# A change to a kernel

A Trainium2 kernel in raw Bass. Each change is traced through the code before it is run; then its result is given, and at the end why.

## The inputs

From the reference program:

~~~python
kernel_name = 'mk_perceiver_d1_seqx_r8_a9fd08'
~~~

The reference program's inputs, by name, type and shape:

~~~text
x: float32 [16, 64, 128]
ctx_1024: float32 [16, 1601, 128]
mask_BxSxS2_if1: int32 [16, 64, 1601]
L0_xattn_Wq: float32 [128, 128]
L0_xattn_bq: float32 [128]
L0_xattn_Wk: float32 [128, 128]
L0_xattn_bk: float32 [128]
L0_xattn_Wv: float32 [128, 128]
L0_xattn_bv: float32 [128]
L0_xattn_Wo: float32 [128, 128]
L0_xattn_bo: float32 [128]
L0_attn_Wq: float32 [1024, 128]
L0_attn_Wk: float32 [1024, 128]
L0_attn_Wv: float32 [1024, 128]
L0_attn_Wo: float32 [128, 1024]
L0_attn_rel_bias: float32 [32, 16]
L0_ffn_router_w: float32 [128, 8]
L0_ffn_router_b: float32 [8]
L0_ffn_w1: float32 [8, 128, 512]
L0_ffn_b1: float32 [8, 512]
L0_ffn_w2: float32 [8, 512, 128]
L0_ffn_b2: float32 [8, 128]
~~~

## The kernel

This version passes the check below. Parts that the changes do not touch are left out, as marked.

~~~python
from contextlib import ExitStack
import concourse.bass as bass
from concourse import mybir
F32 = mybir.dt.float32
F32R = mybir.dt.float32r
BF16 = mybir.dt.bfloat16
I32 = mybir.dt.int32
U32 = mybir.dt.uint32
ALU = mybir.AluOpType
ACT = mybir.ActivationFunctionType
AX = mybir.AxisListType
P = 128
B, SQ, D, SK = 16, 64, 128, 1601
NH, DK = 16, 8
NG = 4
KS = 96
NT = -(-SK // P)
TAIL = SK - (NT - 1) * P
SKP = SK + SK % 2
CH = 4
CW = [512, 512, 512, TAIL]
# ... lines 22 to 37 left out
def cross_attention(nc, io, keep):
    ou, xall, cst, ones = keep.ou, keep.x, keep.constants, keep.ones
    ctxb, ctail, mraw = keep.context, keep.tail, keep.mask_raw
    with ExitStack() as ctx:
        def sb(name, shape, dt=F32):
            return ctx.enter_context(nc.sbuf_tensor(name, shape, dt))
        def sem(name):
            return ctx.enter_context(nc.semaphore(name))
        kst = [sb(f"key_stack{i}", [KS + 2, NG, SKP], F32R) for i in range(2)]
        vx = sb("values", [P, 2, NT, 2 * P])
        st_hi = sb("keys_hi", [P, SK], F32R)
        st_lo = sb("keys_lo", [P, SK], F32R)
        ctxT = sb("context_T", [P, 2, 512])
        probs = sb("probs", [P, 2, 1024])
        q1 = [sb(f"q_pass1_{i}", [KS, 1024], F32R) for i in range(2)]
        q2 = [sb(f"q_pass2_{i}", [KS + 2, 1024], F32R) for i in range(2)]
        qr = sb("q_roles", [P, NG, TOK])
        a1 = [sb(f"mark_pass1_{i}", [P, SK], BF16) for i in range(2)]
        a2 = [sb(f"mark_pass2_{i}", [SQ, SK], BF16) for i in range(2)]
        sjunk = sb("masked_scores_junk", [P, 2, 512], BF16)
        mx = sb("chunk_max", [P, 2, NJ, CH])
        mxr = sb("row_max", [P, NJ])
        asum = sb("mark_sum", [P, 2])
        flr = sb("max_floor", [P, 2])
        negm = sb("neg_max", [P, NJ])
        mh = sb("neg_max_hi_lo", [P, 2 * NJ])
        mrow = sb("neg_max_rows", [2 * NJ, 2, P])
        flag = sb("any_masked", [1, 2], I32)
        xn = sb("x_normed", [P, NTT, D])
        ajunk = xn[:, :, :].rearrange("p t d -> p (t d)").bitcast(BF16)[:, 0:SK]
        xnT = sb("x_normed_T", [P, TOK])
        bst = sb("ln_stats", [P, NTT, 6])
        bag = sb("ln_mean_var", [P, NTT, 2])
        rstd = sb("ln_rstd", [P, NTT])
        ident = cst[:, 0:P]
        bd = cst[0:KS, P:P + NG]
        eps = cst[:, P + NG:P + NG + 1]
        wq = sb("w_q", [P, P])
        wqr = sb("w_q_roles", [P, NG, 3, 32])
        wk = sb("w_k", [P, P])
        wv = sb("w_v", [P, P])
        bqr = sb("b_q_roles", [KS, NG])
        bk = sb("b_k", [P, 1])
        mrhs = sb("mark_rhs", [SQ, 3, 8, SQ], BF16)
        warm = sb("warm", [P, 2])
        s2 = [ctx.enter_context(nc.psum_tensor(f"scores{i}", [P, 1024], F32)) for i in range(2)]
        s1 = [ctx.enter_context(nc.psum_tensor(f"scores_rows{i}", [P, 512], F32)) for i in range(2)]
        po = ctx.enter_context(nc.psum_tensor("out_acc", [P, 512], F32))
        pc = ctx.enter_context(nc.psum_tensor("chunk", [P, 512], F32))
        const_landed = sem("const_landed")
        x_landed = sem("x_landed")
        w_landed = sem("w_landed")
        kvw_landed = sem("kvw_landed")
        ctx_landed = [sem(f"ctx_landed{i}") for i in range(2)]
        mask_landed = sem("mask_landed")
        mark_ready = sem("mark_ready")
        mark2_ready = sem("mark2_ready")
        q1_ready = sem("q1_ready")
        q2_ready = sem("q2_ready")
        reloc_landed = [sem(f"reloc_landed{i}") for i in range(2)]
        negmax_landed = sem("negmax_landed")
        tp_ready = sem("tp_ready")
        ctxT_copied = sem("ctxT_copied")
        kproj_ready = sem("kproj_ready")
        khi_ready = sem("khi_ready")
        klo_ready = sem("klo_ready")
        vproj_ready = sem("vproj_ready")
        v_copied = sem("v_copied")
        unit_ready = sem("unit_ready")
        unit_done = sem("unit_done")
        marksum_ready = sem("marksum_ready")
        max_chain = sem("max_chain")
        negmax_ready = sem("negmax_ready")
        negmax_rows = sem("negmax_rows")
        negmax_copied = sem("negmax_copied")
        scores_ready = sem("scores_ready")
        exp_done = sem("exp_done")
        pv_done = sem("pv_done")
        out_bank_free = sem("out_bank_free")
        init_done = sem("init_done")
        ones_ready = sem("ones_ready")
        dve_seq = sem("dve_seq")
        var_ready = sem("var_ready")
        std_ready = sem("std_ready")
        xn_ready = sem("xn_ready")
        xnT_ready = sem("xnT_ready")
        xnT_copied = sem("xnT_copied")
        qp_ready = sem("qp_ready")
        qr_ready = sem("qr_ready")
        qhi_ready = sem("qhi_ready")
        bq_scaled = sem("bq_scaled")
        pool_passed = sem("pool_passed")
# ... lines 130 to 135 stand in the diff
        def _(sp):
            sp.dma_start(xall[:, :, :], io["x"].rearrange("b s d -> (b s) d").rearrange("(t p) d -> p t d", p=P)).then_inc(x_landed, 16)
            sp.dma_start(cst[:, :], io["constants"]).then_inc(const_landed, 16)
            def load_ctx(b, par):
                src = one(io["ctx"], b)
                if not (isinstance(b, int) and b < 2):
                    sp.wait_ge(tp_ready, CH * (b - 1))
                sp.dma_start(ctxb[:, par, :, :, :].rearrange("p c j d -> p c (j d)"),
                             src[0:3 * 512, :].rearrange("(c p j) d -> p c (j d)", p=P, j=4)).then_inc(ctx_landed[par], 16)
                sp.dma_start(ctail[:, par, :], src[3 * 512:SK, :]).then_inc(ctx_landed[par], 16)
            def load_mask(b):
                if not (isinstance(b, int) and b < 1):
                    sp.wait_ge(mark_ready, b)
                for r in range(2):
                    sp.dma_start(mraw[SQ * r:SQ * r + SQ, :], one(io["mask"], b)).then_inc(mask_landed, 16)
            def relocate(b, par, half, roles=(0, 1, 2)):
                sp.wait_ge(klo_ready, CH * b + 2 * (half + 1))
                lo, hi = (0, 1024) if half == 0 else (1024, SK)
                if half == 0 and not (isinstance(b, int) and b < 2):
                    sp.wait_ge(scores_ready, NT * (b - 2) + 8)
                for role in roles:
                    src = (st_hi, st_lo, st_hi)[role]
                    for g in range(NG):
                        sp.dma_start(kst[par][32 * role:32 * role + 32, g, lo:hi].bitcast(F32),
                                     src[32 * g:32 * g + 32, lo:hi].bitcast(F32)).then_inc(reloc_landed[half], 16)
            def send_negmax(b, par):
                sp.wait_ge(negmax_copied, b + 1)
                sp.wait_ge(q2_ready, b + 1)
                for r in range(2):
                    sp.dma_start(q2[par][KS + r:KS + r + 1, :].rearrange("p (k c) -> p k c", c=P).bitcast(F32),
                                 mrow[NJ * r:NJ * r + NJ, par, :]).then_inc(negmax_landed, 16)
            load_ctx(0, 0)
            sp.dma_start(wk[:, :], io["Wk"]).then_inc(kvw_landed, 16)
            sp.dma_start(wv[:, :], io["Wv"]).then_inc(kvw_landed, 16)
            sp.dma_start(bk[:, :], io["bk"].rearrange("(p a) -> p a", a=1)).then_inc(kvw_landed, 16)
            sp.dma_start(wq[:, :], io["Wq"]).then_inc(w_landed, 16)
            with nc.allow_non_contiguous_dma(reason="a bias of 128 values"):
                for r in range(3):
                    sp.dma_start(bqr[32 * r:32 * r + 32, :], io["bq"].rearrange("(g c) -> c g", c=32)).then_inc(w_landed, 16)
            load_mask(0)
            load_ctx(1, 1)
            relocate(0, 0, 0)
            relocate(0, 0, 1)
            load_mask(1)
            relocate(1, 1, 0, (0, 1))
            send_negmax(0, 0)
            relocate(1, 1, 0, (2,))
            def batch(b, par, chunks, pass1):
                if chunks:
                    load_ctx(b + 2, par)
                    load_mask(b + 2)
                if pass1:
                    relocate(b + 1, 1 - par, 1)
                if chunks:
                    relocate(b + 2, par, 0, (0, 1))
                if pass1:
                    send_negmax(b + 1, 1 - par)
                if chunks:
                    relocate(b + 2, par, 0, (2,))
            with sp.Fori(0, B // 2 - 1) as i:
                batch(2 * i, 0, True, True)
                batch(2 * i + 1, 1, True, True)
            batch(B - 2, 0, False, True)
            sp.wait_ge(tp_ready, CH * B)
            keep.weights.load(sp, io)
            sp.wait_ge(mark_ready, B)
# ... lines 202 to 216 stand in the diff
                    op = pool.tensor_tensor(out[:, :, h, :], qr[0:KS, :, b * SQ:(b + 1) * SQ] if isinstance(b, int)
                                            else qr[0:KS, :, bass.ds(b * SQ, SQ)],
                                            bd[:, h:h + 1].unsqueeze(1).to_broadcast([KS, NG, SQ]), ALU.mult)
                op.then_inc(ready, 1)
            def marks(b, par):
                if not (isinstance(b, int) and b < 2):
                    pool.wait_ge(unit_done, UNITS * (b - 1))
                pool.wait_ge(mask_landed, 32 * (b + 1))
                pool.sem_inc(pool_passed, 1)
                pool.tensor_scalar(a1[par][:, :], mraw[:, :], 0, MARK, ALU.is_le, ALU.mult).then_inc(mark_ready, 1)
            def marks2(b, par):
# ... lines 228 to 234 stand in the diff
            spread(q2[0], 0, q2_ready)
            marks2(0, 0)
            spread(q1[1], 1, q1_ready)
            marks(1, 1)
            spread(q2[1], 1, q2_ready)
            marks2(1, 1)
            def batch(b, par):
                pool.wait_ge(unit_ready, UNITS * (b + 1))
                pool.sem_inc(pool_passed, 1)
                spread(q1[par], b + 2, q1_ready)
                marks(b + 2, par)
                pool.wait_ge(scores_ready, NT * (b + 1))
                pool.sem_inc(pool_passed, 1)
                spread(q2[par], b + 2, q2_ready)
                marks2(b + 2, par)
            with pool.Fori(0, B // 2 - 1) as i:
                batch(2 * i, 0)
                batch(2 * i + 1, 1)
        @block.scalar
        def _(act):
            act.wait_ge(const_landed, 16)
            act.wait_ge(var_ready, 1)
            nc.scalar.activation(rstd[:, :], bag[:, :, 1], ACT.Sqrt, bias=eps).then_inc(std_ready, 1)
            for k in range(2):
                nc.scalar.activation(warm[:, k:k + 1], eps, ACT.Exp).then_inc(exp_done, 1)
            def chunk_copy(b, par, c, step, pc=pc):
                q = CH * b + c
                w = CW[c]
                if step == 0:
                    act.wait_ge(tp_ready, q + 1)
                    if c < 3:
                        nc.scalar.activation(ctxT[:, c % 2, :].rearrange("d (p j) -> d j p", j=4),
                                             pc[:, :].rearrange("d (j p) -> d j p", j=4), ACT.Copy).then_inc(ctxT_copied, 1)
                    else:
                        nc.scalar.activation(ctxT[:, c % 2, 0:w], pc[:, 0:w], ACT.Copy).then_inc(ctxT_copied, 1)
                elif step == 1:
                    act.wait_ge(kproj_ready, q + 1)
                    if not (isinstance(b, int) and b < 1):
                        act.wait_ge(reloc_landed[c // 2], RELOC * b)
                    nc.scalar.activation(st_hi[:, 512 * c:512 * c + w], pc[:, 0:w], ACT.Identity, bias=bk[:, 0:1]).then_inc(khi_ready, 1)
                else:
                    act.wait_ge(vproj_ready, q + 1)
                    if not (isinstance(b, int) and b < 2):
                        act.wait_ge(pv_done, NT * (b - 2) + min(4 * c + 3, NT - 1) + 3)
                    n = 4 if c < 3 else 1
                    r = P if c < 3 else TAIL
                    nc.scalar.activation(vx[0:r, par, 4 * c:4 * c + n, :].rearrange("p t (h e) -> p t h e", e=16)[:, :, :, 0:DK],
                                         pc[0:r, 0:n * P].rearrange("p (t h d) -> p t h d", t=n, d=DK), ACT.Copy).then_inc(v_copied, 1)
            def exp(b, par, t):
                s = NT * b + t
                k = (NT * par + t) % 2
                r = tile_rows(t)
                act.wait_ge(scores_ready, s + 1)
                act.wait_ge(pv_done, s + 1)
                nc.scalar.activation(probs[0:r, k, :], s2[k][0:r, :], ACT.Exp).then_inc(exp_done, 1)
            def mark_sum(b, par):
                act.wait_ge(mark_ready, b + 1)
                nc.scalar.activation(ajunk[:, :], a1[par][:, :], ACT.Identity, accum_out=asum[:, par:par + 1]).then_inc(marksum_ready, 1)
            def query_hi(g):
                act.wait_ge(qp_ready, g + 1)
                nc.scalar.activation(qr[0:KS, g, :].bitcast(F32R), s2[(g + 1) % 2][0:KS, :], ACT.Identity,
# ... lines 296 to 302 stand in the diff
                if c == 2:
                    query_hi(0)
                    query_hi(1)
                for step in (1, 2):
                    for k in (c, c + 1):
                        chunk_copy(0, 0, k, step, (pc, po)[k % 2])
            query_hi(2)
# ... lines 310 to 315 stand in the diff
            def batch(b, par, chunks, pass1):
                for t in range(NT):
                    ahead, c, step = CHUNK_STEPS.get(t - 1, (9, 0, 0))
                    if (ahead == 1 and pass1) or (ahead == 2 and chunks):
                        chunk_copy(b + ahead, (par + ahead) % 2, c, step)
                    exp(b, par, t)
                    if t == 3 and pass1:
                        mark_sum(b + 1, 1 - par)
                if chunks:
                    ahead, c, step = CHUNK_STEPS[NT - 1]
                    chunk_copy(b + ahead, par, c, step)
            with act.Fori(0, B // 2 - 1) as i:
                batch(2 * i, 0, True, True)
                batch(2 * i + 1, 1, True, True)
            batch(B - 2, 0, False, True)
            batch(B - 1, 1, False, False)
        @block.tensor
        def _(pe):
            def turn_tokens():
                for n in range(NTT):
                    pe.wait_ge(xn_ready, n + 1)
                    last = nc.tensor.transpose(s2[0][:, P * n:P * n + P], xn[:, n, :], ident)
                last.then_inc(xnT_ready, 1)
            def query(g):
                pe.wait_ge(xnT_copied, 1)
                if g >= 2:
                    pe.wait_ge(qr_ready, g - 1)
                for n in range(2):
                    last = nc.tensor.matmul(s2[(g + 1) % 2][0:KS, 512 * n:512 * n + 512], wqr[:, g, :, :].rearrange("p r c -> p (r c)"),
                                            xnT[:, 512 * n:512 * n + 512], start=True, stop=True)
                last.then_inc(qp_ready, 1)
            def chunk(b, par, c, step, pc=pc):
                q = CH * b + c
                w = CW[c]
                if step == 0:
                    if c == 0:
                        pe.wait_ge(ctx_landed[par], 16 * (b - par) + 32)
                    if not isinstance(b, int) or b > 0:
                        pe.wait_ge(v_copied, q)
                    elif c >= 2:
                        pe.wait_ge(v_copied, c - 1)
                    for j in range(4 if c < 3 else 1):
                        last = (nc.tensor.transpose(pc[:, P * j:P * j + P], ctxb[:, par, c, j, :], ident) if c < 3 else
                                nc.tensor.transpose(pc[:, 0:TAIL], ctail[:, par, :], ident[0:TAIL, 0:TAIL]))
                    last.then_inc(tp_ready, 1)
                elif step == 1:
                    pe.wait_ge(ctxT_copied, q + 1)
                    nc.tensor.matmul(pc[:, 0:w], wk[:, :], ctxT[:, c % 2, 0:w], start=True, stop=True).then_inc(kproj_ready, 1)
                else:
                    pe.wait_ge(klo_ready, q + 1)
                    for j in range(4 if c < 3 else 1):
# ... lines 367 to 383 stand in the diff
                nc.tensor.transpose(s1[0][0:2 * NJ, 0:P], mh[:, :], ident)
                nc.tensor.matmul(s1[0][0:1, P:P + 1], asum[:, par:par + 1], ones[:, :], start=True, stop=True).then_inc(negmax_rows, 1)
            def score_rows(par, t, p0, p1, first):
                k = (NT * par + t) % 2
                r = tile_rows(t)
                for g in range(NG):
                    last = nc.tensor.matmul(s2[k][0:r, 256 * g:256 * g + 256], kst[par][p0:p1, g, P * t:P * t + r],
                                            q2[par][p0:p1, 256 * g:256 * g + 256], start=first and g % 2 == 0, stop=True,
                                            skip_group_check=True)
                return last
            def mark_scores(par, t):
                k = (NT * par + t) % 2
                r = tile_rows(t)
                for f in range(3):
                    for n in range(2):
                        nc.tensor.matmul(s2[k][0:r, 512 * n:512 * n + 512], a2[par][:, P * t:P * t + r],
                                         mrhs[:, f, :, :].rearrange("p h q -> p (h q)"), start=False, stop=True, skip_group_check=True)
            def scores(b, par, t, masked):
                if t == 0:
                    pe.wait_ge(negmax_landed, 32 * (b + 1))
                pe.wait_ge(exp_done, NT * b + t + 1)
                with pe.If(masked > 0):
                    score_rows(par, t, 0, KS, True)
                    mark_scores(par, t)
                    score_rows(par, t, KS, KS + 2, False).then_inc(scores_ready, 1)
                with pe.Else():
                    score_rows(par, t, 0, KS + 2, True).then_inc(scores_ready, 1)
            def pv(b, par, t, half):
                s = NT * b + t
                k = (NT * par + t) % 2
                r = tile_rows(t)
                if half == 0:
                    pe.wait_ge(exp_done, s + 3)
                    if t == 0:
                        pe.wait_ge(out_bank_free, b + 1)
                for c in range(4):
                    j = 4 * half + c
                    last = nc.tensor.matmul(po[32 * c:32 * c + 32, P * half:P * half + P], vx[0:r, par, t, 32 * j:32 * j + 32],
                                            probs[0:r, k, P * j:P * j + P], start=(t == 0 and half == 0), stop=(t == NT - 1), skip_group_check=True)
                if half == 1:
                    last.then_inc(pv_done, 1)
            pe.wait_ge(const_landed, 16)
# ... lines 426 to 433 stand in the diff
                if c == 2:
                    query(0)
                    query(1)
                for step in (1, 2):
                    for k in (c, c + 1):
                        chunk(0, 0, k, step, (pc, po)[k % 2])
                if c == 0:
# ... lines 441 to 450 stand in the diff
                pe.wait_ge(mark2_ready, b + 1)
                pe.sem_inc(pe_passed, 1)
                masked = pe.value_load(flag[0:1, par:par + 1], min_val=0, max_val=1)
                for t in range(NT):
                    scores(b, par, t, masked)
                    fill = list(range(UNIT_AT[t], UNIT_AT[t] + UNIT_SLOTS[t])) if pass1 else []
                    for half in range(2):
                        if fill:
                            unit(b + 1, 1 - par, fill.pop(0))
                        if t > 0:
                            pv(b, par, t - 1, half)
                    if len(fill) > 1:
                        unit(b + 1, 1 - par, fill.pop(0))
                    ahead, c, step = CHUNK_STEPS.get(t, (9, 0, 0))
                    if (ahead == 1 and pass1) or (ahead == 2 and chunks):
                        chunk(b + ahead, (par + ahead) % 2, c, step)
                    for k in fill:
                        unit(b + 1, 1 - par, k)
                    if t == MAX_SLOT and pass1:
                        max_rows(b + 1, 1 - par)
                pv(b, par, NT - 1, 0)
                pv(b, par, NT - 1, 1)
            with pe.Fori(0, B // 2 - 1) as i:
                batch(2 * i, 0, True, True)
                batch(2 * i + 1, 1, True, True)
            batch(B - 2, 0, False, True)
            batch(B - 1, 1, False, False)
        @block.vector
        def _(dve):
            seq = [0]
            def link(op):
                seq[0] += 1
                op.then_inc(dve_seq, 1)
                dve.wait_ge(dve_seq, seq[0])
            link(nc.vector.memset(vx[:, 0, :, :], 0.0))
            nc.vector.memset(vx[:, 0, :, :].rearrange("p t (h e) -> p (t h) e", e=16)[:, :, DK:DK + 1], 1.0).then_inc(init_done, 1)
            nc.vector.memset(ones[:, :], 1.0)
            nc.vector.memset(sjunk[:, 0, 0:2], 0.0).then_inc(out_bank_free, 1)
            dve.wait_ge(x_landed, 16)
            for n in range(NTT):
                last = nc.vector.bn_stats(bst[:, n, :], xall[:, n, :])
            link(last)
            for n in range(NTT):
                last = nc.vector.bn_aggr(bag[:, n, :], bst[:, n, :])
            last.then_inc(var_ready, 1)
            dve.wait_ge(w_landed, 16 * 4)
            link(nc.vector.tensor_scalar(wq[:, :], wq[:, :], DK ** -0.5, None, ALU.mult))
            for r in range(3):
                nc.vector.tensor_copy(wqr[:, :, r, :], wq[:, :].rearrange("p (g c) -> p g c", c=32))
            nc.vector.tensor_scalar(bqr[:, :], bqr[:, :], DK ** -0.5, None, ALU.mult).then_inc(bq_scaled, 1)
            dve.wait_ge(bq_scaled, 1)
            dve.wait_ge(std_ready, 1)
            dve.wait_ge(var_ready, 1)
            link(nc.vector.reciprocal(rstd[:, :], rstd[:, :]))
            for n in range(NTT):
                nc.vector.tensor_scalar(xn[:, n, :], xall[:, n, :], bag[:, n, 0:1], rstd[:, n:n + 1],
                                        ALU.subtract, ALU.mult).then_inc(xn_ready, 1)
            dve.wait_ge(const_landed, 16)
            for f, w in enumerate((1.0, -1.0, MARK_TO_MASKED)):
                nc.vector.tensor_scalar(mrhs[:, f, :, :], ident[0:SQ, 0:SQ].unsqueeze(1).to_broadcast([SQ, 8, SQ]), w, None, ALU.mult)
            def query_lo(g):
                dve.wait_ge(qhi_ready, g + 1)
                nc.vector.scalar_tensor_tensor(out=qr[64:96, g, :], in0=s2[(g + 1) % 2][64:96, :], scalar=bqr[64:96, g:g + 1],
                                               in1=qr[64:96, g, :], op0=ALU.add, op1=ALU.subtract).then_inc(qr_ready, 1)
            def key_lo(b, c, pc=pc):
                q = CH * b + c
                w = CW[c]
                dve.wait_ge(khi_ready, q + 1)
# ... lines 519 to 531 stand in the diff
                n = 5 * b
                def then(op, k):
                    op.then_inc(max_chain, 1)
                    dve.wait_ge(max_chain, n + k)
                dve.wait_ge(marksum_ready, b + 1)
                nc.vector.tensor_scalar(flr[:, 0:1], asum[:, par:par + 1], 0.0, -3.0e38, ALU.is_equal, ALU.mult).then_inc(max_chain, 1)
                dve.wait_ge(unit_done, UNITS * (b + 1))
                nc.vector.tensor_reduce(mxr[:, :], mx[:, par, :, :], axis=AX.X, op=ALU.max).then_inc(max_chain, 1)
                dve.wait_ge(max_chain, n + 2)
                then(nc.vector.tensor_scalar(flr[:, 1:2], flr[:, 0:1], MASKED, None, ALU.add), 3)
                then(nc.vector.tensor_scalar(negm[:, :], mxr[:, :], flr[:, 1:2], -1.0, ALU.max, ALU.mult), 4)
                then(nc.vector.tensor_copy(mh[:, 0:NJ].bitcast(F32R), negm[:, :]), 5)
                nc.vector.tensor_tensor(mh[:, NJ:2 * NJ].bitcast(F32R), negm[:, :], mh[:, 0:NJ], ALU.subtract).then_inc(negmax_ready, 1)
            def copy_max(b, par):
                dve.wait_ge(negmax_rows, b + 1)
                nc.vector.tensor_copy(mrow[:, par, :], s1[0][0:2 * NJ, 0:P])
                nc.vector.tensor_scalar(flag[0:1, par:par + 1], s1[0][0:1, P:P + 1], 0.0, None, ALU.is_lt).then_inc(negmax_copied, 1)
            key_lo(0, 0, pc)
            key_lo(0, 1, po)
            dve.wait_ge(xnT_ready, 1)
            nc.vector.tensor_copy(xnT[:, :], s2[0][:, :]).then_inc(xnT_copied, 1)
            query_lo(0)
            query_lo(1)
            key_lo(0, 2, pc)
            key_lo(0, 3, po)
            query_lo(2)
            query_lo(3)
            for n in range(9):
# ... lines 560 to 566 stand in the diff
                b = 2 * pair + par
                for t in range(NT):
                    fill = list(range(UNIT_AT[t], UNIT_AT[t] + UNIT_SLOTS[t])) if pass1 else []
                    ahead, c, step = CHUNK_STEPS.get(t - 1, (9, 0, 0))
                    if step == 1 and ((ahead == 1 and pass1) or (ahead == 2 and chunks)):
                        key_lo(b + ahead, c)
                    for k in fill:
                        unit(b + 1, 1 - par, k)
                    if t == MAX_SLOT - 1 and pass1:
                        find_max(b + 1, 1 - par)
                    if t == MAX_SLOT + 1 and pass1:
                        copy_max(b + 1, 1 - par)
                dve.wait_ge(pv_done, NT * (b + 1) + 2)
                nc.vector.tensor_copy(ou[:, pair, :, par, :] if isinstance(b, int) else ou[:, bass.ds(pair, 1), :, par, :].squeeze(1),
                                      po[:, 0:2 * P].rearrange("p (k q) -> p k q", q=SQ)).then_inc(out_bank_free, 1)
            with dve.Fori(0, B // 2 - 1) as i:
                batch(i, 0, True, True)
                batch(i, 1, True, True)
            batch(B // 2 - 1, 0, False, True)
            batch(B // 2 - 1, 1, False, False)
KVH, DH = 4, 64
GA = 4
NE, NHID = 8, 512
HC = NHID // P
NBKT = 32
FAR = -1.0e30
def self_attention(nc, io, keep):
    ou, x, cst, weights = keep.ou, keep.x, keep.constants, keep.weights
    ident = cst[:, 0:P]
    eps = cst[:, P + NG:P + NG + 1]
    with ExitStack() as ctx:
        def sb(name, shape, dt=F32):
            return ctx.enter_context(nc.sbuf_tensor(name, shape, dt))
        def sem(name):
            return ctx.enter_context(nc.semaphore(name))
        pair_sum = sb("w_pair_sums", [P, 2, 3, 2 * P])
        pair_sum_o = sb("w_pair_sums_out", [P, 2, 2 * P])
        wsum = sb("w_group_sums", [P, 4, 2 * P])
        wT = sb("w_attn_T", [P, 4, 2 * P])
        rbm = sb("rel_bias_mean", [NBKT, KVH])
        rel = sb("rel_position_bias", [KVH, 2 * SQ])
        bias_rev = sb("score_bias_reversed", [SQ, KVH, SQ])
        bias = sb("score_bias", [P, KVH, P])
        rd = sb("out_rdenom", [P, 2, 2, 2, 2, 4])
        on = sb("out_norm", [P, NTT, P])
        oT = sb("out_T", [P, 2, 2, P])
        bst = sb("ln_stats_b", [P, NTT, 6])
        bag = sb("ln_aggr_b", [P, NTT, 2])
        rstd = sb("ln_rstd_b", [P, NTT])
        xn = sb("x_normed_b", [P, NTT, D])
        xnT = sb("x_normed_T_b", [P, TOK])
        qT = sb("attn_q_T", [P, KVH, TOK])
        kT = sb("attn_k_T", [P, 2, TOK])
        va = sb("attn_v", [P, NTT, 2 * P])
        sc = sb("attn_scores", [P, NTT, KVH, P])
        ngm = sb("attn_negmax", [P, NTT, KVH])
        pr = sb("attn_exp", [P, NTT, KVH, P])
        pn = sb("attn_probs", [P, 2, KVH, P])
        den = sb("attn_denom", [P, NTT, KVH])
        rden = sb("attn_rdenom", [P, NTT, KVH])
        prT = sb("attn_probs_T", [P, 2, KVH * P])
        aoT = sb("attn_out_T", [P, 2, 2 * P])
        wide = [ctx.enter_context(nc.psum_tensor(f"bank_pair{i}", [P, 1024], F32)) for i in range(2)]
        ps = [None] * 4 + [ctx.enter_context(nc.psum_tensor(f"bank{i}", [P, 512], F32)) for i in range(4, 8)]
        def half_bank(k):
            return wide[k // 2][:, 512 * (k % 2):512 * (k % 2) + 512]
        dve_seq = sem("attn_dve_seq")
        pool_seq = sem("attn_pool_seq")
        rbm_ready = sem("rbm_ready")
        rel_ready = sem("rel_ready")
        rel_copied = sem("rel_copied")
        rev_landed = sem("rev_landed")
        bo_added = sem("bo_added")
        far_set = sem("far_set")
        zeros_set = sem("zeros_set")
        sums_ready = sem("group_sums_ready")
        wT_ready = sem("wT_ready")
        wT_copied = sem("wT_copied")
        bias_ready = sem("bias_ready")
        o_turned = sem("o_turned")
# ... lines 647 to 859 left out
        def _(dve):
# ... lines 861 to 871 left out
            def normalise(m):
                dve.wait_ge(o_turned, m + 1)
                bank = wide[m % 2][:, :].rearrange("p (n a s c e) -> p n a s c e", n=2, a=2, s=2, c=4)
                for n in range(2):
                    for s in range(2):
                        op = nc.vector.reciprocal(rd[:, m % 2, n, s, :, :], bank[:, n, :, s, :, 16 * s + DK])
                link(op)
                for n in range(2):
                    for s in range(2):
                        op = nc.vector.tensor_tensor(on[:, 2 * m + n, :].rearrange("p (a c s d) -> p a c s d", a=2, c=4, s=2)[:, :, :, s, :],
                                                     bank[:, n, :, s, :, 16 * s:16 * s + DK],
                                                     rd[:, m % 2, n, s, :, :].unsqueeze(3).to_broadcast([P, 2, 4, DK]), ALU.mult)
# ... lines 884 to 961 left out
def experts(nc, io, keep):
# ... lines 963 to 965 left out
    with ExitStack() as ctx:
        def sb(name, shape, dt=F32):
            return ctx.enter_context(nc.sbuf_tensor(name, shape, dt))
        def sem(name):
            return ctx.enter_context(nc.semaphore(name))
# ... lines 971 to 1033 left out
        def _(pool):
            pool.iota(iota[:, :], pattern=[[1, NE]], base=0, channel_multiplier=0,
                      allow_small_or_imprecise_dtypes=True).then_inc(iota_ready, 1)
            def split(e, par):
                pool.wait_ge(w1_landed[par], 8 * (e - par) + 16)
                if not (isinstance(e, int) and e < 2):
# ... lines 1040 to 1050 left out
        def _(act):
# ... lines 1052 to 1062 left out
            def relu(e, par):
                for k in range(8):
                    c, th = divmod(k, 2)
                    col = b1[:, HC * e + c:HC * e + c + 1] if isinstance(e, int) else b1[:, bass.ds(HC * e + c, 1)]
                    if k == 0 and not (isinstance(e, int) and e < 2):
# ... lines 1068 to 1077 left out
        def _(pe):
# ... lines 1079 to 1089 left out
            def hidden(e, par):
                pe.wait_ge(w1_split, e + 1)
                for k in range(8):
                    c, th = divmod(k, 2)
                    if not (isinstance(e, int) and 8 * e + k < 4):
# ... lines 1095 to 1100 left out
            def combine(e, par):
                pe.wait_ge(w2_landed[par], 8 * (e - par) + 16)
                pe.wait_ge(h_copied, 8 * e + 8)
                for g in range(2):
                    if not (isinstance(e, int) and e == 0):
# ... lines 1106 to 1130 left out
        def _(dve):
# ... lines 1132 to 1188 left out
            def add(e):
                for g in range(2):
                    dve.wait_ge(y_ready, 2 * e + g + 1)
                    if not (isinstance(e, int) and e == 0):
                        dve.wait_ge(y_added, 2 * e + g)
                    for n in range(4 * g, 4 * g + 4):
                        col = gate[:, n, e:e + 1] if isinstance(e, int) else gate[:, n, bass.ds(e, 1)]
# ... lines 1196 to 1248 left out
def perceiver_program(nc, io):
    keep = Kept()
    with ExitStack() as ctx:
        def sb(name, shape, dt=F32):
            return ctx.enter_context(nc.sbuf_tensor(name, shape, dt))
# ... lines 1254 to 1271 left out
def shape_constants():
# ... lines 1273 to 1275 left out
    for p in range(KS):
        table[p, P + p % 32 // DK] = 1.0
# ... lines 1278 to 1309 left out
~~~

## The check

Each version is built for the chip and then run in the instruction-level simulator with its race detector on. The run must end, and the outputs must be finite and agree with the reference within bounds. A version can fail by a data race, a semaphore race, a deadlock, NaN or inf, wrong values, a read of memory that it has not written, or a refusal by the build. The simulator fills memory that was never written with NaN and refuses most reads of bytes that still belong to an earlier tile. The race detector takes semaphore waits and drains, with what follows from them, as order. Queue order serves between TensorE's matmuls and transposes, except in the row-tile case below; on another engine it does not order a compute instruction's write after an earlier compute instruction's read, whatever the distance. It also counts as data races, when nothing orders them, two engines on one PSUM bank and 32-partition quadrant, reads included; two matmuls from different row tiles of one tiling mode into one bank and quadrant; and two Pool instructions in which different Q7 cores both read or both write the same 16 partitions, the cores being counted from each operand's start partition. A wait on an engine's compute instruction covers its earlier compute instructions. Most reads of SBUF or PSUM bytes last written under another tensor's name are refused, padding included.

## Change 1, to the kernel above

~~~diff
--- before.py
+++ after.py
@@ -130,6 +130,7 @@
         pe_passed = sem("pe_passed")
         dve_passed = sem("dve_passed")
         block = ctx.enter_context(nc.Block())
+        FIRST_BANKS = s1 + [s2[k // 2][:, 512 * (k % 2):512 * (k % 2) + 512] for k in range(4)]
         def one(ap, b):
             return ap[b] if isinstance(b, int) else ap[bass.ds(b, 1)].squeeze(0)
         @block.sync
@@ -202,15 +203,15 @@
             keep.weights.load_rest(sp, io)
         @block.gpsimd
         def _(pool):
-            for k in range(2):
-                pool.memset(kst[k][KS:KS + 2, :, :].bitcast(F32), 1.0).then_inc(ones_ready, 1)
-            pool.wait_ge(ones_ready, 2)
             pool.memset(vx[:, 1, :, :], 0.0).then_inc(ones_ready, 1)
-            pool.wait_ge(ones_ready, 3)
+            pool.wait_ge(ones_ready, 1)
+            pool.memset(vx[:, 1, :, :].rearrange("p t (h e) -> p (t h) e", e=16)[:, :, DK:DK + 1], 1.0).then_inc(init_done, 1)
             for k in range(2):
                 pool.memset(kst[k][0:KS, :, SK:SKP].bitcast(F32), 0.0).then_inc(ones_ready, 1)
-            pool.memset(vx[:, 1, :, :].rearrange("p t (h e) -> p (t h) e", e=16)[:, :, DK:DK + 1], 1.0).then_inc(init_done, 1)
-            pool.wait_ge(ones_ready, 5)
+            pool.wait_ge(ones_ready, 3)
+            def ones_rows(k):
+                pool.memset(kst[k][KS:KS + 2, :, :].bitcast(F32), 1.0).then_inc(ones_ready, 1)
+                pool.wait_ge(ones_ready, 4 + k)
             def spread(dst, b, ready):
                 out = dst[0:KS, :].rearrange("p (g h q) -> p g h q", g=NG, h=4)
                 for h in range(4):
@@ -228,7 +229,10 @@
                 pool.wait_ge(mark_ready, b + 1)
                 pool.sem_inc(pool_passed, 1)
                 pool.tensor_copy(a2[par][:, :], a1[par][0:SQ, :]).then_inc(mark2_ready, 1)
+            ones_rows(0)
             marks(0, 0)
+            pool.wait_ge(mark_ready, 1)
+            ones_rows(1)
             pool.wait_ge(const_landed, 16)
             pool.wait_ge(qr_ready, NG)
             spread(q1[0], 0, q1_ready)
@@ -296,7 +300,7 @@
                                      bias=bqr[:, g:g + 1]).then_inc(qhi_ready, 1)
             act.wait_ge(kvw_landed, 48)
             act.wait_ge(bq_scaled, 1)
-            act.wait_ge(init_done, 2)
+            act.wait_ge(init_done, 1)
             for c in (0, 2):
                 for k in (c, c + 1):
                     chunk_copy(0, 0, k, 0, (pc, po)[k % 2])
@@ -310,6 +314,7 @@
             query_hi(3)
             act.wait_ge(xnT_ready, 1)
             mark_sum(0, 0)
+            act.wait_ge(init_done, 2)
             for c in range(3):
                 for step in range(3):
                     chunk_copy(1, 1, c, step)
@@ -367,17 +372,17 @@
                         r = P if c < 3 else TAIL
                         last = nc.tensor.matmul(pc[0:r, P * j:P * j + P], ctxT[:, c % 2, P * j:P * j + r], wv[:, :], start=True, stop=True)
                     last.then_inc(vproj_ready, 1)
-            def unit(b, par, k):
+            def unit(b, par, k, banks=s1):
                 c, j = divmod(k, NJ)
                 u = UNITS * b + k
                 if k == 0:
                     pe.wait_ge(q1_ready, b + 1)
                 if k in (0, 2 * NJ):
                     pe.wait_ge(reloc_landed[c // 2], RELOC * (b + 1))
-                if not (isinstance(b, int) and u < 2):
-                    pe.wait_ge(unit_done, u - 1)
+                if not (isinstance(b, int) and u < len(banks)):
+                    pe.wait_ge(unit_done, u + 1 - len(banks))
                 w = CW[c] + CW[c] % 2
-                nc.tensor.matmul(s1[k % 2][:, 0:w], q1[par][0:KS, P * j:P * j + P],
+                nc.tensor.matmul(banks[k % len(banks)][:, 0:w], q1[par][0:KS, P * j:P * j + P],
                                  kst[par][0:KS, j // 2, 512 * c:512 * c + w], start=True, stop=True).then_inc(unit_ready, 1)
             def max_rows(b, par):
                 pe.wait_ge(negmax_ready, b + 1)
@@ -426,8 +431,6 @@
             for k in range(2):
                 nc.tensor.transpose(po[:, 0:P], ident, ident).then_inc(pv_done, 1)
             pe.wait_ge(kvw_landed, 48)
-            pe.wait_ge(init_done, 2)
-            pe.wait_ge(ones_ready, 5)
             for c in (0, 2):
                 for k in (c, c + 1):
                     chunk(0, 0, k, 0, (pc, po)[k % 2])
@@ -441,10 +444,13 @@
                     turn_tokens()
             query(2)
             query(3)
+            pe.wait_ge(ones_ready, 3)
             for n in range(9):
                 chunk(1, 1, n // 3, n % 3)
                 for k in range(4 * n, min(4 * n + 4, UNITS)):
-                    unit(0, 0, k)
+                    unit(0, 0, k, FIRST_BANKS)
+            pe.wait_ge(init_done, 2)
+            pe.wait_ge(ones_ready, 5)
             max_rows(0, 0)
             def batch(b, par, chunks, pass1):
                 pe.wait_ge(negmax_copied, b + 1)
@@ -519,13 +525,15 @@
                 nc.vector.scalar_tensor_tensor(out=st_lo[:, 512 * c:512 * c + w], in0=pc[:, 0:w], scalar=bk[:, 0:1],
                                                in1=st_hi[:, 512 * c:512 * c + w].bitcast(F32), op0=ALU.add,
                                                op1=ALU.subtract).then_inc(klo_ready, 1)
-            def unit(b, par, k):
+            def unit(b, par, k, banks=s1):
                 c, j = divmod(k, NJ)
                 if k == 0:
                     dve.wait_ge(mark_ready, b + 1)
                 dve.wait_ge(unit_ready, UNITS * b + k + 1)
                 dve.sem_inc(dve_passed, 1)
-                nc.vector.tensor_tensor_reduce(out=sjunk[:, k % 2, 0:CW[c]], in0=s1[k % 2][:, 0:CW[c]], in1=a1[par][:, 512 * c:512 * c + CW[c]],
+                if banks is not s1 and k >= 2:
+                    dve.wait_ge(unit_done, k - 1)
+                nc.vector.tensor_tensor_reduce(out=sjunk[:, k % 2, 0:CW[c]], in0=banks[k % len(banks)][:, 0:CW[c]], in1=a1[par][:, 512 * c:512 * c + CW[c]],
                                                scale=1.0, scalar=-3.0e38, op0=ALU.add, op1=ALU.max,
                                                accum_out=mx[:, par, j, c:c + 1]).then_inc(unit_done, 1)
             def find_max(b, par):
@@ -560,7 +568,7 @@
                 if n % 3 == 2:
                     key_lo(1, n // 3)
                 for k in range(4 * n, min(4 * n + 4, UNITS)):
-                    unit(0, 0, k)
+                    unit(0, 0, k, FIRST_BANKS)
             find_max(0, 0)
             copy_max(0, 0)
             def batch(pair, par, chunks, pass1):
~~~

### Trace

1. The hunks, in order.
   - Block head: `FIRST_BANKS = s1 + [...]` names six PSUM banks, two from `s1` and four halves of `s2[0]` and `s2[1]`.
   - Pool start: `vx[:, 1]` is zeroed and marked first, then the two `SK:SKP` columns of `kst`. The ones rows 96:98 move into `ones_rows(k)`. `ones_ready` is renumbered.
   - Pool: `ones_rows(0)`, `marks(0, 0)`, a wait on `mark_ready`, `ones_rows(1)`.
   - ACT: `init_done` wait lowered from 2 to 1, and a wait for 2 added before the batch 1 copies.
   - PE `unit`: new `banks` argument, reuse distance `len(banks)`.
   - PE start: waits `init_done` 2 and `ones_ready` 5 move after the first units, and `ones_ready` 3 is added before them.
   - DVE `unit`: reads `banks`, with an own-engine wait on `unit_done`.
   - DVE start: first units pass `FIRST_BANKS`.

2. Bank list. For k = 0..3, `s2[k // 2][:, 512 * (k % 2):512 * (k % 2) + 512]` gives four 512-column fp32 slices of 2 KiB each, one bank each. `banks[...][:, 0:w]` slices a view again with w at most 512. Each matmul stays in one bank. VectorE may read PSUM, and `in1` is in SBUF, so only one tensor input is from PSUM. These operands are legal.

3. Who held `s2` before unit 2? `query(2)` wrote `s2[1]` and `query(3)` wrote `s2[0]`. ACT reads them in `query_hi`, and DVE in `query_lo`, which waits `qhi_ready` and increments `qr_ready`. Unit 0 waits `q1_ready` 1. Pool raises that after `pool.wait_ge(qr_ready, NG)`, so all four `query_lo` are done, and each followed its `query_hi`. The `xnT` copy was closed by `xnT_copied` before `query`. Unit 2 is therefore ordered after every reader of `s2`.

4. Reuse of the six banks on PE. The wait is `unit_done >= u + 1 - 6`. u = 0..5: none. u = 6: value 1, so unit 0 has been read from bank 0. u = 17: value 12, so unit 11 has left bank 5. u = 31: value 26, so unit 25 has left bank 1. With `s1` the expression is u - 1, the old one. `unit(1, ..., 0)` waits 31 and comes after `negmax_copied` 1, which covers all 32 reads and `copy_max`.

5. `s2` handed to scores. `scores(0, 0, 0)` comes after `pe.wait_ge(negmax_copied, b + 1)`. That increment follows `find_max` on DVE, which waited `unit_done` 32. The first `score_rows` per bank uses `start`, so old bits do not matter. `max_rows(0, 0)` writes `s1[0]` after `negmax_ready`, past the same 32. Closed.

6. `sjunk[:, k % 2]`: does unit k's write still follow unit k - 2's? Formerly PE's wait u - 1 carried that through `unit_ready`. Now unit 2 waits `unit_done` 1, unit 16 waits 15, unit 31 waits 30; each covers unit k - 2. Only DVE raises that semaphore. `mx` columns are distinct, and `find_max` waits for 32. The order is complete.

7. Columns 1601:1602. TAIL = 1601 - 1536 = 65, so w = 66 for c = 3 and the unit reads up to 1602. Pool's count is `vx` = 1, `kst[0]` columns = 2, `kst[1]` columns = 3. PE's `pe.wait_ge(ones_ready, 3)` before the units covers both. Units read rows 0:96 only. Rows 96:98 are read by `score_rows`, after `ones_ready` 5.

8. Pool cores. `ones_rows` starts at partition 96, so core 0 writes partitions that core 6 writes in full-height operands. Before `ones_rows(0)`, `ones_ready` 3 covers the earlier memsets, including the strided `vx` one. After it, `ones_ready` 4 is awaited before `marks(0, 0)`. Then `mark_ready` 1 precedes `ones_rows(1)`, and value 5 follows. The strided write of `vx` follows `ones_ready` 1. This agrees with the Trainium skill's GPSIMD page, which says that program order does not order the cores and a completion wait is needed.

9. Does anything wait in a circle? Pool needs `mask_landed` 32 for `marks(0, 0)`, a load without a wait on batch 0. ACT's `init_done` 2 needs only early memsets. In the nine-trip loop, DVE does units 0..7, then `key_lo(1, 0)` at n = 2. PE step 2 of chunk 0 waits for that `klo_ready`, while PE has already issued units 0..7. The last chunk at n = 8 follows units 28..31, issued at n = 7. No cycle.

10. `vx` data. Part 1: ACT writes in `chunk_copy(1, 1, ...)` after `init_done` 2, which needs both increments. PE waits 2 before the first `pv`. Part 0: ACT's first v copy waits `vproj_ready`, behind `klo_ready`, behind DVE work later than its initial memsets. `bq_scaled` 1 also covers them. The data is ordered either way.

11. The semaphore itself. `init_done` has two incrementers: DVE's strided memset of `vx[:, 0]` and Pool's of `vx[:, 1]`. Nothing orders Pool's against DVE's: at that point Pool has waited only on its own `ones_ready`. The old waits were all for 2, the total, so which came first was immaterial. The new `act.wait_ge(init_done, 1)` asks for one of two. Pool's increment can be the one that brings the value to 1, or DVE's can. That is a wait that different increments can meet.

12. Does `act.wait_ge(bq_scaled, 1)`, one line earlier, remove it? DVE raises `bq_scaled` after its `init_done` increment, so DVE's is certainly in when ACT reaches the wait, and the wait cannot pass wrongly. Pool's increment, however, has no order with ACT's wait at 1: it may land before or after it, and either increment may have been the one that raised the value to 1. The check names an increment not ordered with a wait as a fault of its own, without needing harmed data. Other first-trip counters such as `ones_ready`, `unit_done` and `mark_ready` have one incrementing engine whose counts come in order; this one does not.

13. Finding. Banks, counts, initial writes and Pool core order all close. What is left is the lowered ACT wait on `init_done`, shared by DVE and Pool. Data stays safe through `bq_scaled` and `klo_ready`, so wrong values or a data race are unlikely. A semaphore race report is the most likely first failure; if the detector accepts the wait as already met by DVE's ordered increment, the kernel should pass.

Verdict before the run: it fails with a semaphore race (chance of passing: 36 in 100).

### Result

The version passed the check.

## Why change 1 passed

A near version failed with a data race:

~~~text
RaceCondition: Single-core race (core 0)
WRITE(masked_scores_junk) without proper synchronization with prior op WRITE(masked_scores_junk) which is DVE instruction #47, but this WRITE is only synchronized with DVE instructions through #46.
[cut]
~~~

From that version to this one:

~~~diff
--- before.py
+++ after.py
@@ -532,4 +532,6 @@
                 dve.wait_ge(unit_ready, UNITS * b + k + 1)
                 dve.sem_inc(dve_passed, 1)
+                if banks is not s1 and k >= 2:
+                    dve.wait_ge(unit_done, k - 1)
                 nc.vector.tensor_tensor_reduce(out=sjunk[:, k % 2, 0:CW[c]], in0=banks[k % len(banks)][:, 0:CW[c]], in1=a1[par][:, 512 * c:512 * c + CW[c]],
                                                scale=1.0, scalar=-3.0e38, op0=ALU.add, op1=ALU.max,
~~~

The change could most easily have broken at `sjunk[:, k % 2, 0:CW[c]]`, which DVE units k and k-2 both write.

Before the change, PE's wait ordered them: unit k waited for `unit_done` k-1, and DVE inherited that through `unit_ready`. With six banks the wait becomes `u + 1 - len(banks)`, that is k-5, so it covers only units up to k-6. Units 2 to 5 get no such wait at all.

The near version lacks only `if banks is not s1 and k >= 2:` with `dve.wait_ge(unit_done, k - 1)`, and its message names two unsynchronised writes of `masked_scores_junk`. Counting the printed DVE instructions from 1, without waits and increments, the second late `query_lo` is 46 and unit 0 is 47. `q1_ready` carries order through 46, so the pair is likely unit 0 and unit 2.

The added wait asks for 1 at unit 2 and 30 at unit 31, which covers unit k-2 each time. The later units use `s1` and keep the old PE wait. The deciding rule comes from the message and the check: queue order on DVE does not order these writes.

The six banks are also safe: `q1_ready` follows every reader of `s2`, and each reuse waits for the unit six earlier.

On a chip. No chip run of this version is shown, and a pass in the simulator leaves that open.

The trace in hindsight. Steps 11 to 13 went wrong. Step 11 calls `act.wait_ge(init_done, 1)` "a wait that different increments can meet", and step 12 keeps the charge after finding the line that guarantees the value. It was assumed that two incrementing engines suffice for a report. Step 12 also says that the check names an increment not ordered with a wait as a fault; the check lists a semaphore race but does not define it so.

The preceding wait is `act.wait_ge(bq_scaled, 1)`; DVE raises `bq_scaled` after its `init_done` increment, and the check says that a wait on an engine's compute instruction covers its earlier compute instructions. So the value is at least 1 before ACT reaches the wait. Pool's increment can only raise it further, and nothing lowers it. The wait therefore holds on every schedule, and what needs Pool's memset waits for 2 later. How the detector judged it is not shown; the run shows only that no race was reported.

Step 6 has the real risk and the right numbers: 1, 15 and 30. The bank counts of step 4 and the order of step 9 also recount correctly. The fault that the trace named was not reported in the passing version.

To carry over. When a change adds banks and so loosens the producer's reuse wait, check each other buffer, such as a two-slot junk output, whose order had come through that wait. Before calling a lowered wait on a shared semaphore a race, check whether increments that the engine's earlier waits already cover meet its value, and, if they do not, whether each increment that it does not count is ordered after the wait or after the increments that it counts.
